# A change to a kernel

A Trainium2 kernel in raw Bass. Each change is traced through the code before it is run; then its result is given, and at the end why.

## The inputs

From the reference program:

~~~python
kernel_name = 'mk_gnn_resnorm_d2_gnn_r32_423d06'
~~~

The reference program's inputs, by name, type and shape:

~~~text
x: float32 [50000, 128]
src: int32 [50000]
dst: int32 [50000]
edge_attr_64: float32 [50000, 64]
L0_gnn_W_edge: float32 [128, 128]
L0_gnn_b_edge: float32 [128]
L0_gnn_W_agg: float32 [256, 128]
L0_gnn_b_agg: float32 [128]
L1_gnn_Wq: float32 [128, 128]
L1_gnn_bq: float32 [128]
L1_gnn_Wk: float32 [128, 128]
L1_gnn_bk: float32 [128]
L1_gnn_Wv: float32 [128, 128]
L1_gnn_bv: float32 [128]
L1_gnn_We: float32 [64, 128]
L1_gnn_Wskip: float32 [128, 128]
L1_gnn_bskip: float32 [128]
L1_gnn_g1: float32 [128]
L1_gnn_b1: float32 [128]
L1_gnn_g2: float32 [128]
L1_gnn_b2: float32 [128]
L1_gnn_Wf1: float32 [128, 512]
L1_gnn_bf1: float32 [512]
L1_gnn_Wf2: float32 [512, 128]
L1_gnn_bf2: float32 [128]
~~~

## The kernel

This version passes the check below. Parts that the changes do not touch are left out, as marked.

~~~python
import concourse.bass as bass
from concourse import mybir
from contextlib import ExitStack
F32 = mybir.dt.float32
BF16 = mybir.dt.bfloat16
I32 = mybir.dt.int32
ALU = mybir.AluOpType
ACT = mybir.ActivationFunctionType
AXX = mybir.AxisListType.X
P = 128
N = 50000
E = 50000
D = 128
ED = 64
H = 8
C = D // H
F = 4 * D
LAYERS = 3
T = 4
GR = T * P
NG = -(-N // GR)
NP = NG * GR
NT = NG * T
HALF = NG // 2
# ... lines 25 to 39 stand in the diff
        return
    eng.wait_ge(sem, base + count)
    if eng.engine == mybir.EngineType.SP:
        eng.nop(nofuse=True)
# ... lines 44 to 48 left out
def turns(eng, turn):
    def straight(n):
        def do(lag, step):
            if 0 <= n + lag < NG:
                step(n + lag, (n + lag) % 2, (n + lag) // 2)
        turn(do)
# ... lines 55 to 63 left out
def rows_of_group(t, g, width):
    return t[bass.ds(g * GR, GR), :].rearrange("(p k) f -> p (k f)", k=T)
class Core:
    def __init__(self, nc, ctx):
        self.nc, self.ctx = nc, ctx
# ... lines 69 to 75 stand in the diff
        self.kv_rows = dram("kv_rows", [NP, 2 * D], F32)
        self.q_rows = dram("q_rows", [NP, D], F32)
        self.skip_rows = dram("skip_rows", [NP, D], F32)
        self.x1_rows = dram("x1_rows", [NP, D], F32)
        self.same = ctx.enter_context(nc.sbuf_tensor("same", [P, NP], BF16))
# ... lines 81 to 87 stand in the diff
        self.not_earlier = ctx.enter_context(nc.sbuf_tensor("not_earlier", [P, P], BF16))
        self.ones = ctx.enter_context(nc.sbuf_tensor("ones", [P, P], BF16))
        self.digits = ctx.enter_context(nc.sbuf_tensor("digits", [P, LOW], BF16))
        self.bank = [ctx.enter_context(nc.psum_tensor(f"bank{b}", [P, 512], F32)) for b in range(8)]
# ... lines 92 to 95 left out
    def sem(self, name):
        self.sems.append(self.nc.alloc_semaphore(name=name))
        return self.sems[-1]
# ... lines 99 to 102 left out
FULL = E // (P * P) * P * P
NB = FULL // (P * P)
LOW, HIGH = 256, 256
assert NP <= LOW * HIGH and NB + 1 == T
def load_blocks(sp, tile, vec, count, shift, sem):
    mid = (count - FULL - shift) // P
    rest = count - FULL - shift - mid * P
    tail = "" if len(vec.shape) == 1 else " w"
    sp.dma_start(tile[:, 0:NB], vec[shift:shift + FULL].rearrange(f"(b j p){tail} -> j b p{tail}", b=NB, p=P)).then_inc(sem, 16)
    at = FULL + shift
# ... lines 113 to 116 left out
def make_identity(core):
    nc = core.nc
    done = core.sem("mask_step")
# ... lines 120 to 135 left out
def sort_by_window(core, dst, src, x, W_edge, b_edge, W_agg):
    nc, bank = core.nc, core.bank
    with ExitStack() as s:
        def sb(name, shape, dt=F32):
            return s.enter_context(nc.sbuf_tensor(name, shape, dt))
        def two(name, shape, dt=F32):
            return [sb(f"{name}{k}", shape, dt) for k in range(2)]
        src_i, dst_i, part_i = sb("so_src_i", [P, T, P], I32), sb("so_dst_i", [P, T, P], I32), [sb(f"so_part_i{k}", [P, T, P], I32) for k in range(3)]
        col_i, win_i = sb("so_col_i", [P, T, P], I32), sb("so_win_i", [P, T, P], I32)
        parts_f = [sb(f"so_parts_f{k}", [P, T, P]) for k in range(3)]
        table = sb("so_window_table", [P, NT])
# ... lines 147 to 163 stand in the diff
            return rows.rearrange("(c p r) f -> c p (r f)", c=CLEARS, p=P)[c]
        filled, loaded, bits_ok, col_ok, flt, tr, tab = (core.sem("so_" + x) for x in (
            "filled", "loaded", "bits", "columns", "floats", "transposed", "tables"))
        with nc.Block() as block:
            @block.sync
            def _(sp):
                sp.wait_ge(filled, 2)
# ... lines 171 to 203 left out
        hot, cnt, hist, scan_ok, base_ok = (core.sem("so_" + x) for x in ("onehots", "counted", "counts", "inclusive", "bases"))
        with nc.Block() as block:
            @block.vector
            def _(dve):
                nc.vector.memset(zeros[:, :], 0.0).then_inc(zero_ok, 1)
                def body(i):
                    for k in range(2):
# ... lines 211 to 215 left out
                        last.then_inc(hot, 1)
                halves(dve, body)
                dve.wait_ge(cnt, NG)
                nc.vector.tensor_copy(count[:, :], bank[0][0:1, 0:LOW]).then_inc(hist, 1)
                dve.wait_ge(hist, 1)
# ... lines 221 to 226 stand in the diff
                def body(i):
                    for k in range(2):
                        pe.wait_ge(hot, 2 * i + k + 1)
# ... lines 230 to 235 left out
        rank_hot, v_ok, v_read, pos_ok, int_ok, pay_ok = (core.sem("so_" + x) for x in (
# ... lines 237 to 239 left out
        with nc.Block() as block:
            @block.sync
            def _(sp):
                with nc.allow_non_contiguous_dma(reason="one bias value per partition"):
                    sp.dma_start(w_edge[:, :], W_edge).then_inc(w_in, 16)
                    sp.dma_start(w_agg[:, :], W_agg[0:D, :]).then_inc(w_in, 16)
                    sp.dma_start(bias_edge[:, :], b_edge.rearrange("(p a) -> p a", a=1)).then_inc(w_in, 16)
                for c in range(CLEARS):
                    sp.dma_start(clear_part(core.conv_rows, c), zeros[:, :]).then_inc(cleared, 16)
                def load_x(g, k, i):
# ... lines 250 to 252 left out
                    else:
                        sp.dma_start(x_rows[k][:, :], rows_of_group(x, g, D)).then_inc(x_in[k], 16)
                def store_h(g, k, i):
                    reached(sp, h0_ok, g + 1)
# ... lines 257 to 263 stand in the diff
                    do(-3, store_messages)
                turns(sp, step)
                for k in range(2):
                    sp.wait_ge(h0_st[k], 16 * HALF)
                    sp.wait_ge(m0_st[k], 16 * HALF)
                sp.wait_ge(cleared, CLEARS * 16)
            @block.vector
            def _(dve):
# ... lines 272 to 277 left out
                def pick(tiles):
                    def step(g, k, i):
                        for t in tiles:
# ... lines 281 to 284 left out
                            nc.vector.tensor_tensor_reduce(out=picked[:, :], in0=onehot[k][:, t, :], in1=V[t % 2], scale=1.0, scalar=0.0,
                                                           op0=ALU.mult, op1=ALU.add, accum_out=pos_f[k][:, t:t + 1]).then_inc(v_read, 1)
                    return step
                def positions(g, k, i):
# ... lines 289 to 304 stand in the diff
                for v in V:
                    nc.tensor.matmul(v, ones_row[:, :], base_row[:, :], start=True, stop=True)
                pe.wait_ge(w_in, 48)
                def ranks(tiles):
                    def step(g, k, i):
# ... lines 310 to 312 left out
                        for t in tiles:
                            first = isinstance(g, int) and g == 0
# ... lines 315 to 321 left out
                            nc.tensor.matmul(V[t % 2], core.earlier[:, :], onehot[k][:, t, :], start=False, stop=True,
                                             skip_group_check=True).then_inc(v_ok, 1)
# ... lines 324 to 330 left out
                def edge_product(g, k, i):
                    pe.wait_ge(h0_ok, g + 1)
                    reached(pe, u0_ok, g - 1)
# ... lines 334 to 340 stand in the diff
                    last.then_inc(m0_mm, 1)
                def step(do):
                    do(0, ranks((0, 1)))
                    do(0, turn_x)
                    do(-1, messages)
                    do(0, ranks((2, 3)))
                    do(0, edge_product)
                turns(pe, step)
            @block.scalar
            def _(act):
                act.wait_ge(w_in, 48)
                def payloads(g, k, i):
                    reached(act, moved[k], 64 * i)
                    nc.scalar.activation(pay[k][:, :, :], payload[:, bass.ds(g * T, T), :], ACT.Copy).then_inc(pay_ok, 1)
                def h_copy(g, k, i):
                    act.wait_ge(x_t, g + 1)
                    reached(act, h0_st[k], 16 * i)
                    reached(act, u0_mm, g - 1)
                    nc.scalar.activation(h_out[k][:, :], bank[k][:, :], ACT.Copy).then_inc(h0_ok, 1)
                def edge_relu(g, k, i):
# ... lines 361 to 370 stand in the diff
                def move(g, k, i):
                    pool.wait_ge(pay_ok, g + 1)
                    pool.wait_ge(int_ok, g + 1)
                    pool.nop(nofuse=True)
                    for t in range(T):
                        pool.indirect_dma_start(core.by_window, bass.IndirectOffsetOnAxis(ap=pos_i[k][:, t:t + 1], axis=0),
                                                pay[k][:, t, :], None, bounds_check=NP - 1, oob_is_err=False).then_inc(moved[k], 16)
                def step(do):
                    do(0, move)
# ... lines 380 to 382 left out
def window_tables(core):
    nc = core.nc
    with ExitStack() as s:
        def sb(nm, shape, dt):
# ... lines 387 to 416 stand in the diff
            for n, tile in enumerate((col_f, dst_f)):
                for b in range(T):
                    last = nc.tensor.transpose(core.bank[n][:, b * P:(b + 1) * P], tile[:, b, :], core.ident[:, :])
                last.then_inc(transposed, 1)
def index_tables(core, name, load):
    nc = core.nc
    with ExitStack() as s:
        def sb(nm, shape, dt):
            return s.enter_context(nc.sbuf_tensor(name + nm, shape, dt))
# ... lines 426 to 432 left out
        filled, loaded, float_ok, eq_ok, tabs, transposed, same_ok = (core.sem(name + x) for x in (
# ... lines 434 to 448 left out
        def _(dve):
# ... lines 450 to 462 left out
            nc.vector.scalar_tensor_tensor(out=end_f[:, :, :], in0=eq_f[:, :, :], scalar=float(FAR), in1=here_f[:, :, :],
                                           op0=ALU.mult, op1=ALU.add).then_inc(eq_ok, 1)
            for n in range(3):
                dve.wait_ge(transposed, n + 1)
                nc.vector.tensor_copy(tabs_sb[n][:, 0:NT], core.bank[n][:, 0:NT]).then_inc(tabs, 1)
        @block.tensor
        def _(pe):
            pe.wait_ge(float_ok, 3)
            for n, (tile, ready) in enumerate(((other_f, 2), (cap_f, 3), (end_f, 4))):
                pe.wait_ge(eq_ok, ready)
                for b in range(T):
                    last = nc.tensor.transpose(core.bank[n][:, b * P:(b + 1) * P], tile[:, b, :], core.ident[:, :])
# ... lines 475 to 512 stand in the diff
                with nc.allow_non_contiguous_dma(reason="one bias value per partition"):
                    sp.dma_start(w_edge[:, :], W_edge).then_inc(wts, 16)
                    sp.dma_start(w_agg_a[:, :], W_agg[0:D, :]).then_inc(wts, 16)
# ... lines 516 to 693 stand in the diff
    last.then_inc(chain, 1)
    dve.wait_ge(chain, at + 1)
    dve.nop(nofuse=True)
    for t in range(T):
        last = nc.vector.bn_aggr(moments[:, t, :], stats[:, t, :])
    return last
def inverse_deviation(nc, pool, chain, at, moments, eps_var, half, out):
    pool.nop(nofuse=True)
    nc.gpsimd.tensor_scalar(eps_var[:, :], moments[:, :, 1], EPS, None, ALU.add).then_inc(chain, 1)
    pool.wait_ge(chain, at + 1)
    return nc.gpsimd.tensor_tensor(out[:, :], eps_var[:, :], half[:, :], ALU.pow)
def project_nodes(core, x, w, b):
    nc, bank, ident = core.nc, core.bank, core.ident
    NPJ = 4 * D
    with ExitStack() as s:
        def sb(name, shape, dt=F32):
            return s.enter_context(nc.sbuf_tensor(name, shape, dt))
        def two(name, shape, dt=F32):
            return [sb(f"{name}{k}", shape, dt) for k in range(2)]
        weights, bias = sb("pn_weights", [D, NPJ]), sb("pn_bias", [P, NPJ])
        x_in, h_in = two("pn_x_in", [P, T, D]), two("pn_h_in", [D, GR])
# ... lines 715 to 720 left out
        wts, half_ok, same_in = core.sem("pn_weights_in"), core.sem("pn_half_ready"), core.sem("pn_flags_in")
# ... lines 722 to 753 left out
            def turn(do):
                do(0, store_x1)
                do(3, load)
                do(0, spread_flags)
                do(-1, store)
# ... lines 759 to 784 left out
            def turn(do):
                do(2, turn_h)
                do(0, turn_x1)
                do(-1, project)
# ... lines 789 to 795 left out
            def turn(do):
                do(0, x1_columns)
# ... lines 798 to 812 left out
            def turn(do):
                do(0, add_bias)
                do(1, power)
# ... lines 816 to 845 left out
            def turn(do):
                do(0, normalize)
                do(1, add_h)
                do(-1, add_biases)
            turns(dve, turn)
def attention(core, edge_attr, We):
    nc, bank, ident = core.nc, core.bank, core.ident
    with ExitStack() as s:
        def sb(name, shape, dt=F32):
            return s.enter_context(nc.sbuf_tensor(name, shape, dt))
        def two(name, shape, dt=F32):
            return [sb(f"{name}{k}", shape, dt) for k in range(2)]
# ... lines 858 to 867 left out
        inv, rows = sb("at_inv", [P, T * H]), two("at_rows", [P, T, D])
        attr_bank, e_bank, logit_bank, weight_bank, decay_bank, wv_bank, num_bank, den_bank = bank
        wts, setup, rest_in = core.sem("at_weights_in"), core.sem("at_setup"), core.sem("at_rest_in")
        g_in, a_in, sc_out = ([core.sem(f"at_{n}{k}") for k in range(2)] for n in ("gathered", "attr_in", "scattered"))
# ... lines 872 to 894 left out
            def turn(do):
                do(3, load)
# ... lines 897 to 980 left out
            def turn(do):
                do(-2, turn_weight)
                do(-2, expand_decay)
                do(-3, turn_back)
                do(-2, turn_weighted)
                do(0, turn_logits)
                do(1, edge_features)
# ... lines 988 to 1009 left out
            def turn(do):
                do(-2, decay_copy)
                do(0, breaks)
                do(0, logit_copy)
                do(1, attr_copy)
                do(-1, exponentials)
# ... lines 1016 to 1084 left out
            def turn(do):
                do(-2, weigh)
                do(-2, den_scan)
                do(0, edge_logits)
                do(-2, num_scan)
                do(-3, divide)
                do(-1, maxima)
            turns(dve, turn)
def feed_forward(core, w, out):
    nc, bank, ident = core.nc, core.bank, core.ident
    FC = F // P
    with ExitStack() as s:
        def sb(name, shape, dt=F32):
            return s.enter_context(nc.sbuf_tensor(name, shape, dt))
        def two(name, shape, dt=F32):
            return [sb(f"{name}{k}", shape, dt) for k in range(2)]
# ... lines 1101 to 1114 left out
        wts, half_ok = core.sem("ff_weights_in"), core.sem("ff_half_ready")
# ... lines 1116 to 1118 left out
        y_ok, xh_ok, xh_t, h_ok, f1, ge, f2, z_ok, z_t, dev_ok, xb_ok, v_ok, fin_ok = (core.sem("ff_" + n) for n in names)
# ... lines 1120 to 1147 left out
            def turn(do):
                do(4, load_y)
                do(0, load_x1)
                do(-4, store)
# ... lines 1152 to 1168 left out
                def step(g, k, i):
                    pool.wait_ge(mom_ok[m], g + 1)
                    reached(pool, used, g - 1)
                    inverse_deviation(nc, pool, pow_c[m], g, mom[m][k], epv[m][k], half, rstd[m][k]).then_inc(rstd_ok[m], 1)
                return step
            def turn(do):
                do(3, add_y)
                do(-2, power(2, fin_ok))
                do(-1, add_b2)
                do(2, power(0, xh_ok))
                do(-1, power(1, v_ok))
# ... lines 1180 to 1184 left out
                def step(g, k, i):
                    dve.wait_ge(mom_ok[m], g + 1)
                    dve.wait_ge(rstd_ok[m], g + 1)
                    reached(dve, used, g - 1)
                    dve.nop(nofuse=True)
                    nc.vector.scalar_tensor_tensor(out=shift[m][k][:, :], in0=mom[m][k][:, :, 0], scalar=-1.0, in1=rstd[m][k][:, :],
                                                   op0=ALU.mult, op1=ALU.mult).then_inc(shift_ok[m], 1)
# ... lines 1192 to 1225 left out
            def turn(do):
                do(1, mean_shift(0, xh_ok))
                do(-1, residual)
                do(-2, v_sum)
                do(2, y_moments)
                do(-1, z_deviation)
                do(-2, mean_shift(2, fin_ok))
# ... lines 1233 to 1249 left out
                def step(g, k, i):
                    if c == 0:
                        pe.wait_ge(h_ok, g + 1)
                    reached(pe, ge, FC * g + 1 if c == 3 else FC * (g - 1) + (FC if c == 0 else c + 1))
                    nc.tensor.matmul(hid_bank[c][:, :], w1[:, c * P:(c + 1) * P], h_c[k][:, :], start=True, stop=True).then_inc(f1, 1)
                return step
            def output(c):
                def step(g, k, i):
                    pe.wait_ge(ge, FC * g + c + 1)
                    if c == 0:
                        reached(pe, z_ok, g - 1)
                    product = nc.tensor.matmul(out_bank[k][:, :], w2[:, c, :], act_c[c][:, :], start=(c == 0), stop=(c == FC - 1))
                    if c == FC - 1:
                        product.then_inc(f2, 1)
# ... lines 1264 to 1284 left out
                def step(g, k, i):
                    act.wait_ge(f1, FC * g + c + 1)
                    if c == 0:
                        reached(act, f2, g)
                    nc.scalar.activation(act_c[c][:, :], hid_bank[c][:, :], ACT.Gelu, bias=bf1[:, c:c + 1]).then_inc(ge, 1)
# ... lines 1290 to 1313 left out
        core = Core(nc, ctx)
# ... lines 1315 to 1346 left out
~~~

## The check

Each version is built for the chip and then run in the instruction-level simulator with its race detector on. The run must end, and the outputs must be finite and agree with the reference within bounds. A version can fail by a data race, a semaphore race, a deadlock, NaN or inf, wrong values, a read of memory that it has not written, or a refusal by the build. The simulator fills memory that was never written with NaN and refuses most reads of bytes that still belong to an earlier tile.

## Change 1, to the kernel above

~~~diff
--- before.py
+++ after.py
@@ -25,15 +25,17 @@
 LAG = 4
 W = 2 * P
 NW = NP // W
-PAIR = 2
-NI = NT // PAIR
 RING = 4
+PARTS = 3
+TILES = 8
+HOTS = 4
+AHEAD = 4
 LAST = (N - (NG - 1) * GR) // T
 PAD_DST = 60000
 FAR = 65536
 BIG = 3.0e38
 EPS = 1e-5
-assert NI % RING == 0 and RING <= NW
+assert NW % RING == 0 and NT % TILES == 0 and AHEAD < TILES - 1
 assert NG % 2 == 0 and (N - (NG - 1) * GR) % T == 0 and N == E
 def reached(eng, sem, count, base=0):
     if isinstance(count, int) and count <= 0:
@@ -69,7 +71,7 @@
         def dram(name, shape, dt):
             return nc.dram_tensor(name, shape, dt, kind="Internal").ap()
         self.h_cols = dram("h_cols", [D, NP], F32)
-        self.msg_rows = [dram(f"msg_rows{k}", [NP, D], F32) for k in range(2)]
+        self.msg_rows = [dram(f"msg_rows{k}", [NP, PARTS * D], BF16) for k in range(2)]
         self.conv_rows = dram("conv_rows", [NP, D], F32)
         self.same_row = dram("same_row", [1, NP + 1], BF16)
         self.by_window = dram("by_window", [NP, 2], I32)
@@ -81,7 +83,7 @@
         self.other_idx = ctx.enter_context(nc.sbuf_tensor("other_idx", [P, NT], I32))
         self.node_idx = ctx.enter_context(nc.sbuf_tensor("node_idx", [P, NT], I32))
         self.end_idx = ctx.enter_context(nc.sbuf_tensor("end_idx", [P, NT], I32))
-        self.windows_done = ctx.enter_context(nc.sbuf_tensor("windows_done", [1, NI + 8], I32))
+        self.last_tile = ctx.enter_context(nc.sbuf_tensor("last_tile", [1, LOW + 8], I32))
         self.column = ctx.enter_context(nc.sbuf_tensor("column", [P, NT], F32))
         self.ident = ctx.enter_context(nc.sbuf_tensor("ident", [P, P], F32))
         self.earlier = ctx.enter_context(nc.sbuf_tensor("earlier", [P, P], BF16))
@@ -147,17 +149,19 @@
         payload = sb("so_payload", [P, NT, 2], I32)
         ones_col, ones_row = sb("so_ones_col", [P, 1], BF16), sb("so_ones_row", [1, P])
         zero_row = sb("so_zero_row", [P, LOW], BF16)
+        final, final_i, rest = sb("so_final", [1, LOW]), sb("so_final_i", [1, LOW], I32), sb("so_rest", [P, GR])
         count, incl, base_row = sb("so_count", [1, LOW]), sb("so_incl", [1, LOW]), sb("so_base", [1, LOW])
         onehot = two("so_onehot", [P, T, LOW], BF16)
         picked = sb("so_picked", [P, LOW])
         w_edge, w_agg, bias_edge = sb("so_w_edge", [D, D]), sb("so_w_agg", [D, D]), sb("so_b_edge", [D, 1])
         x_rows = two("so_x_rows", [P, GR])
-        h_out, msg_c, msg_out = two("so_h_out", [D, GR]), two("so_msg_cols", [D, GR]), two("so_msg_out", [P, GR])
+        h_out, msg_c, msg_out = two("so_h_out", [D, GR]), two("so_msg_cols", [D, GR]), two("so_msg_out", [P, T, PARTS, D], BF16)
         CLEARS = 14
         zeros = sb("so_zeros", [P, NP * D // (CLEARS * P)])
         w_in, zero_ok, cleared, x_t = (core.sem("so_" + n) for n in ("weights_in", "zeros_ready", "rows_cleared", "x_transposed"))
         h0_ok, u0_mm, u0_ok, m0_mm, m0_ok = (core.sem("so_" + n) for n in (
             "h0_ready", "u0_product", "u0_ready", "m0_product", "m0_ready"))
+        hi_ok, rest_ok, mid_ok = core.sem("so_hi_ready"), core.sem("so_rest_ready"), core.sem("so_mid_ready")
         x_in, h0_st, m0_st = ([core.sem(f"so_{n}{k}") for k in range(2)] for n in ("x_in", "h0_stored", "m0_stored"))
         pos_f, pos_i, pay = two("so_pos_f", [P, T]), two("so_pos_i", [P, T], I32), two("so_pay", [P, T, 2], I32)
         def clear_part(rows, c):
@@ -221,6 +225,13 @@
                 nc.vector.tensor_tensor_scan(incl[:, :], count[:, :], count[:, :], 0.0, ALU.add, ALU.bypass).then_inc(scan_ok, 1)
                 dve.wait_ge(scan_ok, 1)
                 nc.vector.tensor_tensor(base_row[:, :], incl[:, :], count[:, :], ALU.subtract).then_inc(base_ok, 1)
+                nc.vector.tensor_scalar(final[:, :], incl[:, :], -1.0, 0.0, ALU.add, ALU.max).then_inc(base_ok, 1)
+                dve.wait_ge(base_ok, 2)
+                nc.vector.tensor_copy(final_i[:, :], final[:, :]).then_inc(base_ok, 1)
+                nc.vector.memset(core.last_tile[:, :], 0).then_inc(base_ok, 1)
+                dve.wait_ge(base_ok, 4)
+                nc.vector.tensor_scalar(core.last_tile[0:1, 1:LOW + 1], final_i[:, :], P.bit_length() - 1, None,
+                                        ALU.logical_shift_right).then_inc(base_ok, 1)
             @block.tensor
             def _(pe):
                 nc.tensor.matmul(bank[0][0:1, 0:LOW], ones_col[:, :], zero_row[:, :], start=True, stop=True)
@@ -257,7 +268,8 @@
                     sp.dma_start(core.h_cols[:, bass.ds(g * GR, GR)], h_out[k][:, :]).then_inc(h0_st[k], 16)
                 def store_messages(g, k, i):
                     reached(sp, m0_ok, g + 1)
-                    sp.dma_start(rows_of_group(core.msg_rows[0], g, D), msg_out[k][:, :]).then_inc(m0_st[k], 16)
+                    sp.dma_start(rows_of_group(core.msg_rows[0], g, PARTS * D),
+                                 msg_out[k][:, :, :, :].rearrange("p t d f -> p (t d f)")).then_inc(m0_st[k], 16)
                 def step(do):
                     do(1, load_x)
                     do(0, store_h)
@@ -289,16 +301,21 @@
                     dve.wait_ge(v_read, T * g + T)
                     reached(dve, moved[k], 64 * i)
                     nc.vector.tensor_copy(pos_i[k][:, :], pos_f[k][:, :]).then_inc(int_ok, 1)
-                def message_copy(g, k, i):
-                    dve.wait_ge(m0_mm, g + 1)
-                    reached(dve, m0_st[k], 16 * i)
-                    nc.vector.tensor_copy(msg_out[k][:, :], bank[6 + k][:, :]).then_inc(m0_ok, 1)
+                def low_parts(g, k, i):
+                    rows, left = (z.rearrange("p (t f) -> p t f", t=T) for z in (bank[6 + k][:, :], rest[:, :]))
+                    dve.wait_ge(hi_ok, g + 1)
+                    reached(dve, m0_ok, g)
+                    nc.vector.tensor_tensor(left, rows, msg_out[k][:, :, 0, :], ALU.subtract).then_inc(rest_ok, 1)
+                    dve.wait_ge(rest_ok, g + 1)
+                    nc.vector.tensor_copy(msg_out[k][:, :, 1, :], left).then_inc(mid_ok, 1)
+                    dve.wait_ge(mid_ok, g + 1)
+                    nc.vector.tensor_tensor(msg_out[k][:, :, 2, :], left, msg_out[k][:, :, 1, :], ALU.subtract).then_inc(m0_ok, 1)
                 def step(do):
                     do(0, pick((0, 1)))
                     do(1, onehots)
                     do(0, pick((2, 3)))
                     do(0, positions)
-                    do(-2, message_copy)
+                    do(-2, low_parts)
                 turns(dve, step)
             @block.tensor
             def _(pe):
@@ -334,7 +351,7 @@
                     nc.tensor.matmul(bank[2 + k][:, :], w_edge[:, :], h_out[k][:, :], start=True, stop=True).then_inc(u0_mm, 1)
                 def messages(g, k, i):
                     pe.wait_ge(u0_ok, g + 1)
-                    reached(pe, m0_ok, g - 1)
+                    reached(pe, rest_ok, g - 1)
                     for t in range(T):
                         last = nc.tensor.matmul(bank[6 + k][:, t * P:(t + 1) * P], msg_c[k][:, t * P:(t + 1) * P], w_agg[:, :],
                                                 start=True, stop=True)
@@ -361,10 +378,15 @@
                     act.wait_ge(u0_mm, g + 1)
                     reached(act, m0_mm, g - 1)
                     nc.scalar.activation(msg_c[k][:, :], bank[2 + k][:, :], ACT.Relu, bias=bias_edge[:, 0:1]).then_inc(u0_ok, 1)
+                def hi_part(g, k, i):
+                    act.wait_ge(m0_mm, g + 1)
+                    reached(act, m0_st[k], 16 * i)
+                    nc.scalar.activation(msg_out[k][:, :, 0, :], bank[6 + k][:, :].rearrange("p (t f) -> p t f", t=T), ACT.Copy).then_inc(hi_ok, 1)
                 def step(do):
                     do(0, payloads)
                     do(0, h_copy)
                     do(0, edge_relu)
+                    do(-1, hi_part)
                 turns(act, step)
             @block.gpsimd
             def _(pool):
@@ -387,30 +409,22 @@
             return s.enter_context(nc.sbuf_tensor("wt_" + nm, shape, dt))
         pair_i = sb("pair_i", [P, T, P, 2], I32)
         col_f, dst_f = sb("col_f", [P, T, P], F32), sb("dst_f", [P, T, P], F32)
-        ends = sb("ends", [1, NI], I32)
-        filled, loaded, float_ok, transposed, tabs, ends_in = (core.sem("wt_" + x) for x in (
-            "filled", "loaded", "floats", "transposed", "tables", "ends_in"))
+        filled, loaded, float_ok, transposed, tabs = (core.sem("wt_" + x) for x in (
+            "filled", "loaded", "floats", "transposed", "tables"))
         block = s.enter_context(nc.Block())
         @block.sync
         def _(sp):
             sp.wait_ge(filled, 1)
             load_blocks(sp, pair_i, core.by_window, NP, 0, loaded)
-            with nc.allow_non_contiguous_dma(reason="one number of every W edges"):
-                sp.dma_start(ends[:, :], core.by_window.rearrange("(u e) w -> u e w", u=NI)[:, PAIR * P - 1, 0].rearrange("(a u) -> a u", a=1)).then_inc(ends_in, 16)
         @block.vector
         def _(dve):
             nc.vector.memset(pair_i[:, :, :, :], 0).then_inc(filled, 1)
-            nc.vector.memset(core.windows_done[:, :], 0).then_inc(tabs, 1)
             dve.wait_ge(loaded, 32)
             nc.vector.tensor_copy(col_f[:, :, :], pair_i[:, :, :, 0]).then_inc(float_ok, 1)
             nc.vector.tensor_copy(dst_f[:, :, :], pair_i[:, :, :, 1]).then_inc(float_ok, 1)
             dve.wait_ge(transposed, 2)
             nc.vector.tensor_copy(core.column[:, :], core.bank[0][:, 0:NT]).then_inc(tabs, 1)
             nc.vector.tensor_copy(core.other_idx[:, 0:NT], core.bank[1][:, 0:NT]).then_inc(tabs, 1)
-            dve.wait_ge(ends_in, 16)
-            dve.wait_ge(tabs, 1)
-            nc.vector.tensor_scalar(core.windows_done[0:1, 1:NI + 1], ends[0:1, :], W.bit_length() - 1, None,
-                                    ALU.logical_shift_right).then_inc(tabs, 1)
         @block.tensor
         def _(pe):
             pe.wait_ge(float_ok, 2)
@@ -475,38 +489,48 @@
                 last.then_inc(transposed, 1)
 def message_passing(core, W_edge, b_edge, W_agg, b_agg):
     nc, bank = core.nc, core.bank
-    agg_bank, edge_bank, msg_bank = bank[0][:, 0:W], bank[1][:, 0:W], bank[2][:, 0:W]
+    agg_bank, edge_bank, msg_bank = ([bank[2 * n + k][:, 0:W] for k in range(2)] for n in range(3))
     with ExitStack() as s:
         def sb(name, shape, dt=F32):
             return s.enter_context(nc.sbuf_tensor(name, shape, dt))
         w_edge, w_agg_a, w_agg_h = sb("mp_w_edge", [D, D]), sb("mp_w_agg_a", [D, D]), sb("mp_w_agg_h", [D, D])
         bias_edge, bias_agg = sb("mp_b_edge", [D, 1]), sb("mp_b_agg", [D, 1])
-        places, first_col = sb("mp_places", [P, W]), sb("mp_first_col", [P, NW])
-        gathered = [sb(f"mp_gathered{r}", [P, PAIR, D]) for r in range(RING)]
-        edge_hot = [sb(f"mp_edge_hot{k}", [P, PAIR, W]) for k in range(2)]
-        next_hot = sb("mp_next_hot", [P, PAIR, W])
-        h_in, h_out = sb("mp_h_in", [D, RING * W]), sb("mp_h_out", [D, RING * W])
-        msg_c, msg_out = sb("mp_msg_cols", [D, W]), sb("mp_msg_out", [P, RING * W])
-        wts = core.sem("mp_weights_in")
-        g_in, h_ld, h_st, m_st = ([core.sem(f"mp_{n}{r}") for r in range(RING)] for n in (
-            "gathered", "h_loaded", "h_stored", "m_stored"))
-        tabs_ok, edge_hot_ok, next_hot_ok = core.sem("mp_place_tables"), core.sem("mp_edge_hots"), core.sem("mp_next_hots")
-        edge_mm, win_mm, h_in_ok = core.sem("mp_edge_added"), core.sem("mp_window_opened"), core.sem("mp_h_in")
-        h_ok, u_ok, m_ok = core.sem("mp_h_ready"), core.sem("mp_u_ready"), core.sem("mp_m_ready")
-        u_mm, m_mm = core.sem("mp_u_product"), core.sem("mp_m_product")
-        h_free, m_free = core.sem("mp_h_slot_free"), core.sem("mp_m_slot_free")
-        def layer_work(eng, edge, node):
-            with eng.Fori(0, NI // RING) as j:
+        first_col = sb("mp_first_col", [P, NW])
+        gathered = sb("mp_gathered", [P, TILES * PARTS * D], BF16)
+        tile_hot = sb("mp_tile_hot", [P, HOTS * W], BF16)
+        edge_hot = [sb(f"mp_edge_hot{k}", [P, W], BF16) for k in range(2)]
+        h_in, h_out = ([sb(f"mp_h_{n}{r}", [D, W]) for r in range(RING)] for n in ("in", "out"))
+        msg_c = [sb(f"mp_msg_cols{k}", [D, W]) for k in range(2)]
+        rest = sb("mp_rest", [P, W])
+        msg_out = [sb(f"mp_msg_out{r}", [P, 2, PARTS, D], BF16) for r in range(RING)]
+        wts, tabs_ok = core.sem("mp_weights_in"), core.sem("mp_place_tables")
+        h_ld, h_st, m_st = ([core.sem(f"mp_{n}{r}") for r in range(RING)] for n in ("h_loaded", "h_stored", "m_stored"))
+        g_in = [core.sem(f"mp_gathered{r}") for r in range(TILES)]
+        tile_in, tile_hot_ok, edge_hot_ok = core.sem("mp_tile_in"), core.sem("mp_tile_hots"), core.sem("mp_edge_hots")
+        tile_mm, win_mm = core.sem("mp_tile_added"), core.sem("mp_block_summed")
+        h_ok, u_mm, u_ok, m_mm = core.sem("mp_h_ready"), core.sem("mp_u_product"), core.sem("mp_u_ready"), core.sem("mp_m_product")
+        hi_ok, rest_ok, mid_ok, m_ok = core.sem("mp_hi_ready"), core.sem("mp_rest_ready"), core.sem("mp_mid_ready"), core.sem("mp_m_ready")
+        def blocks(eng, turn):
+            def straight(n):
+                def do(lag, step):
+                    if 0 <= n + lag < NW:
+                        step(n + lag, (n + lag) % RING, (n + lag) // RING)
+                turn(do)
+            for n in range(-1, RING):
+                straight(n)
+            with eng.Fori(1, NW // RING - 1) as j:
                 for r in range(RING):
-                    i = RING * j + r
-                    done = eng.value_load(core.windows_done[0:1, bass.ds(i, 1)], min_val=0, max_val=NW - 1)
-                    due = eng.value_load(core.windows_done[0:1, bass.ds(i + 1, 1)], min_val=0, max_val=NW - 1)
-                    edge(i, j, r, done)
-                    with eng.If(done < due):
-                        with eng.Fori(done, due) as n:
-                            node(n, i, r)
-        def slot(n):
-            return (n % RING) * W if isinstance(n, int) else (n & (RING - 1)) * W
+                    turn(lambda lag, step: step(RING * j + r + lag, (r + lag) % RING, j + (r + lag) // RING))
+            for n in range(NW - RING, NW + 3):
+                straight(n)
+        def edge_tiles(eng, n, more):
+            lo = eng.value_load(core.last_tile[0:1, bass.ds(n, 1)], min_val=0, max_val=NT - 1)
+            hi = eng.value_load(core.last_tile[0:1, bass.ds(n + 1, 1)], min_val=0, max_val=NT - 1)
+            def further():
+                with eng.If(lo < hi):
+                    with eng.Fori(lo, hi) as i:
+                        more(i)
+            return lo, further
         with nc.Block() as block:
             @block.sync
             def _(sp):
@@ -516,178 +540,148 @@
                     sp.dma_start(w_agg_h[:, :], W_agg[D:2 * D, :]).then_inc(wts, 16)
                     sp.dma_start(bias_edge[:, :], b_edge.rearrange("(p a) -> p a", a=1)).then_inc(wts, 16)
                     sp.dma_start(bias_agg[:, :], b_agg.rearrange("(p a) -> p a", a=1)).then_inc(wts, 16)
-                sp.sem_inc(h_free, RING)
-                sp.sem_inc(m_free, RING)
-                loads, h_stores, m_stores = [0] * RING, [0] * RING, [0] * RING
                 for layer in range(LAYERS):
+                    wins, turns_done = layer * NW, layer * (NW // RING)
                     to = core.msg_rows[(layer + 1) % 2]
                     def load(n):
-                        r = n % RING
-                        loads[r] += 1
-                        sp.dma_start(h_in[:, r * W:(r + 1) * W], core.h_cols[:, n * W:(n + 1) * W]).then_inc(h_ld[r], 16)
-                    def loaded(n):
-                        sp.wait_ge(h_ld[n % RING], 16 * loads[n % RING])
-                        sp.sem_inc(h_in_ok, 1)
+                        sp.dma_start(h_in[n % RING][:, :], core.h_cols[:, n * W:(n + 1) * W]).then_inc(h_ld[n % RING], 16)
                     def store_h(n):
-                        r = n % RING
-                        h_stores[r] += 1
-                        reached(sp, h_ok, 1 + layer * NW + n + 1)
-                        sp.dma_start(core.h_cols[:, n * W:(n + 1) * W], h_out[:, r * W:(r + 1) * W]).then_inc(h_st[r], 16)
+                        reached(sp, h_ok, wins + n + 1)
+                        sp.dma_start(core.h_cols[:, n * W:(n + 1) * W], h_out[n % RING][:, :]).then_inc(h_st[n % RING], 16)
                     def store_messages(n):
-                        r = (n + 2) % RING
-                        m_stores[r] += 1
-                        reached(sp, m_ok, 1 + layer * (NW + 2) + n + 3)
+                        reached(sp, m_ok, wins + n + 1)
                         rows = to[n // 2 * GR:n // 2 * GR + GR, :].rearrange("(p k) f -> p k f", k=T)[:, n % 2 * 2:n % 2 * 2 + 2, :]
-                        sp.dma_start(rows, msg_out[:, r * W:(r + 1) * W].rearrange("p (k f) -> p k f", k=2)).then_inc(m_st[r], 16)
-                    for r in range(RING):
-                        if h_stores[r]:
-                            sp.wait_ge(h_st[r], 16 * h_stores[r])
+                        sp.dma_start(rows, msg_out[n % RING][:, :, :, :].rearrange("p k d f -> p k (d f)")).then_inc(m_st[n % RING], 16)
+                    if layer:
+                        for r in range(RING):
+                            sp.wait_ge(h_st[r], 16 * turns_done)
                     for n in range(RING - 1):
                         load(n)
-                    for n in range(RING - 2):
-                        loaded(n)
-                    for n in range(NW + 2):
+                    for n in range(NW + 3):
                         if n + RING - 1 < NW:
-                            if n:
-                                reached(sp, win_mm, layer * NW + n)
+                            reached(sp, win_mm, wins + n)
                             load(n + RING - 1)
-                        if n + RING - 2 < NW:
-                            loaded(n + RING - 2)
                         if n < NW:
                             store_h(n)
-                        if layer < LAYERS - 1:
-                            if n >= 2:
-                                store_messages(n - 2)
-                                if n >= 4:
-                                    sp.wait_ge(m_st[(n - 2) % RING], 16 * m_stores[(n - 2) % RING])
-                            if 2 <= n:
-                                sp.sem_inc(m_free, 1)
-                        if 2 <= n:
-                            sp.wait_ge(h_st[(n - 2) % RING], 16 * h_stores[(n - 2) % RING])
-                            sp.sem_inc(h_free, 1)
-                    if layer < LAYERS - 1:
-                        for r in range(RING):
-                            sp.wait_ge(m_st[r], 16 * m_stores[r])
-                        sp.sem_inc(m_free, 2)
+                        if layer < LAYERS - 1 and n >= 3:
+                            store_messages(n - 3)
+                for r in range(RING):
+                    sp.wait_ge(h_st[r], 16 * LAYERS * (NW // RING))
             @block.gpsimd
             def _(pool):
-                stores = [0] * RING
                 for layer in range(LAYERS):
                     if layer:
-                        for n in range(NW):
-                            stores[(n + 2) % RING] += 1
                         for r in range(RING):
-                            pool.wait_ge(m_st[r], 16 * stores[r])
-                    for i in range(NI):
-                        r = i % RING
-                        reached(pool, edge_mm, 2 + layer * NI + i - RING + 2 if layer or i >= RING else 0)
-                        for c in range(PAIR):
-                            at = i * PAIR + c
-                            pool.indirect_dma_start(gathered[r][:, c, :], None, core.msg_rows[layer % 2],
-                                                    bass.IndirectOffsetOnAxis(ap=core.other_idx[:, at:at + 1], axis=0)).then_inc(g_in[r], 16)
+                            pool.wait_ge(m_st[r], 16 * layer * (NW // RING))
+                    for i in range(NT + AHEAD):
+                        if i < NT:
+                            if i >= TILES:
+                                pool.wait_ge(tile_mm, HOTS + layer * (NT - 1) + i - TILES + 1)
+                            r = i % TILES
+                            pool.indirect_dma_start(gathered[:, r * PARTS * D:(r + 1) * PARTS * D], None, core.msg_rows[layer % 2],
+                                                    bass.IndirectOffsetOnAxis(ap=core.other_idx[:, i:i + 1], axis=0)).then_inc(g_in[r], 16)
+                        if i >= AHEAD:
+                            at = i - AHEAD
+                            pool.wait_ge(g_in[at % TILES], 16 * (layer * (NT // TILES) + at // TILES + 1))
+                            pool.sem_inc(tile_in, 1)
             @block.tensor
             def _(pe):
                 pe.wait_ge(wts, 5 * 16)
                 for layer in range(LAYERS):
-                    edges, wins, turn, last = layer * NI, layer * NW, layer * (NI // RING), layer == LAYERS - 1
-                    def add_pair(r, hots):
-                        for c in range(PAIR):
-                            product = nc.tensor.matmul(agg_bank, gathered[r][:, c, :], hots[:, c, :], start=False, stop=True, skip_group_check=True)
+                    wins, extra, turns_done, last = layer * NW, layer * (NT - 1), layer * (NW // RING), layer == LAYERS - 1
+                    def add_tile(k, i, hot):
+                        at = (i % TILES if isinstance(i, int) else i & (TILES - 1)) * (PARTS * D)
+                        for d in range(PARTS):
+                            product = nc.tensor.matmul(agg_bank[k], gathered[:, bass.ds(at + d * D, D)], hot, start=False, stop=True,
+                                                       skip_group_check=True)
                         return product
-                    def edge(i, j, r, done):
-                        pe.wait_ge(g_in[r], 32 * (turn + j + 1))
-                        pe.wait_ge(edge_hot_ok, edges + i + 1)
-                        add_pair(r, edge_hot[r % 2]).then_inc(edge_mm, 1)
-                    def messages(n):
-                        pe.wait_ge(u_ok, 1 + layer * (NW + 1) + n)
-                        pe.wait_ge(m_ok, 1 + layer * (NW + 2) + n)
+                    def open_block(n, r, j):
+                        pe.wait_ge(h_ld[r], 16 * (turns_done + j + 1))
+                        reached(pe, h_ok, wins + n - 1)
+                        nc.tensor.matmul(agg_bank[r % 2], w_agg_h[:, :], h_in[r][:, :], start=True, stop=True)
+                    def sum_edges(n, r, j):
+                        def more(i):
+                            pe.wait_ge(tile_in, layer * NT + i + 2)
+                            pe.wait_ge(tile_hot_ok, extra + i + 1)
+                            add_tile(r % 2, i + 1, tile_hot[:, bass.ds((i & (HOTS - 1)) * W, W)]).then_inc(tile_mm, 1)
+                        lo, further = edge_tiles(pe, n, more)
+                        if isinstance(n, int) and n == 0:
+                            pe.wait_ge(tile_in, layer * NT + 1)
+                        pe.wait_ge(edge_hot_ok, wins + n + 1)
+                        add_tile(r % 2, lo, edge_hot[r % 2][:, :])
+                        further()
+                        pe.sem_inc(win_mm, 1)
+                    def edge_product(n, r, j):
+                        pe.wait_ge(h_ok, wins + n + 1)
+                        nc.tensor.matmul(edge_bank[r % 2], w_edge[:, :], h_out[r][:, :], start=True, stop=True).then_inc(u_mm, 1)
+                    def messages(n, r, j):
+                        pe.wait_ge(u_ok, wins + n + 1)
+                        reached(pe, rest_ok, wins + n - 1)
                         for c in range(2):
-                            product = nc.tensor.matmul(msg_bank[:, c * P:(c + 1) * P], msg_c[:, c * P:(c + 1) * P], w_agg_a[:, :],
+                            product = nc.tensor.matmul(msg_bank[r % 2][:, c * P:(c + 1) * P], msg_c[r % 2][:, c * P:(c + 1) * P], w_agg_a[:, :],
                                                        start=True, stop=True)
                         product.then_inc(m_mm, 1)
-                    def edge_product(n):
-                        pe.wait_ge(h_ok, 1 + layer * NW + n)
-                        nc.tensor.matmul(edge_bank, w_edge[:, :], h_out[:, bass.ds(slot(n + RING - 1), W)], start=True, stop=True).then_inc(u_mm, 1)
-                    def open_window(n):
-                        pe.wait_ge(h_in_ok, wins + n + 1)
-                        return nc.tensor.matmul(agg_bank, w_agg_h[:, :], h_in[:, bass.ds(slot(n), W)], start=True, stop=True)
-                    def node(n, i, r):
+                    def turn(do):
+                        do(0, sum_edges)
+                        do(1, open_block)
                         if not last:
-                            messages(n)
-                            edge_product(n)
-                        pe.wait_ge(h_ok, 1 + wins + n + 1)
-                        open_window(n + 1)
-                        pe.wait_ge(next_hot_ok, layer * (NW - 1) + n + 1)
-                        add_pair(r, next_hot).then_inc(win_mm, 1)
-                    if layer:
-                        pe.wait_ge(h_ok, 1 + wins)
-                    open_window(0).then_inc(win_mm, 1)
-                    layer_work(pe, edge, node)
-                    if not last:
-                        messages(NW - 1)
-                        edge_product(NW - 1)
-                        messages(NW)
-                        edge_product(NW)
-                        messages(NW + 1)
+                            do(-1, edge_product)
+                            do(-2, messages)
+                    blocks(pe, turn)
             @block.scalar
             def _(act):
                 act.wait_ge(wts, 5 * 16)
-                act.wait_ge(tabs_ok, 5)
                 for layer in range(LAYERS):
-                    edges, wins, last = layer * NI, layer * NW, layer == LAYERS - 1
-                    def close_window(n, i):
-                        act.wait_ge(edge_mm, 2 + edges + i + 1)
+                    wins, turns_done, last = layer * NW, layer * (NW // RING), layer == LAYERS - 1
+                    def close_block(n, r, j):
                         act.wait_ge(win_mm, wins + n + 1)
-                        act.wait_ge(h_free, wins + n + 1)
-                        nc.scalar.activation(h_out[:, bass.ds(slot(n), W)], agg_bank, ACT.Relu, bias=bias_agg[:, 0:1]).then_inc(h_ok, 1)
-                    def message_rows(n):
-                        act.wait_ge(m_mm, layer * (NW + 2) + n + 1)
-                        act.wait_ge(m_free, layer * (NW + 2) + n + 1)
-                        nc.scalar.activation(msg_out[:, bass.ds(slot(n), W)], msg_bank, ACT.Copy).then_inc(m_ok, 1)
-                    def edge_relu(n):
-                        act.wait_ge(u_mm, layer * (NW + 1) + n + 1)
-                        act.wait_ge(m_mm, layer * (NW + 2) + n + 1)
-                        nc.scalar.activation(msg_c[:, :], edge_bank, ACT.Relu, bias=bias_edge[:, 0:1]).then_inc(u_ok, 1)
-                    def node(n, i, r):
-                        close_window(n, i)
+                        reached(act, h_st[r], 16 * (turns_done + j))
+                        nc.scalar.activation(h_out[r][:, :], agg_bank[r % 2], ACT.Relu, bias=bias_agg[:, 0:1]).then_inc(h_ok, 1)
+                    def edge_relu(n, r, j):
+                        act.wait_ge(u_mm, wins + n + 1)
+                        nc.scalar.activation(msg_c[r % 2][:, :], edge_bank[r % 2], ACT.Relu, bias=bias_edge[:, 0:1]).then_inc(u_ok, 1)
+                    def hi_part(n, r, j):
+                        act.wait_ge(m_mm, wins + n + 1)
+                        reached(act, m_st[r], 16 * (turns_done + j))
+                        nc.scalar.activation(msg_out[r][:, :, 0, :], msg_bank[r % 2].rearrange("p (k f) -> p k f", k=2), ACT.Copy).then_inc(hi_ok, 1)
+                    def turn(do):
+                        do(0, close_block)
                         if not last:
-                            message_rows(n)
-                            edge_relu(n)
-                    layer_work(act, lambda i, j, r, done: None, node)
-                    close_window(NW - 1, NI - 1)
-                    if not last:
-                        message_rows(NW - 1)
-                        edge_relu(NW - 1)
-                        message_rows(NW)
-                        edge_relu(NW)
-                        message_rows(NW + 1)
+                            do(-1, edge_relu)
+                            do(-2, hi_part)
+                    blocks(act, turn)
             @block.vector
             def _(dve):
-                nc.vector.tensor_copy(places[:, :], core.digits[:, :]).then_inc(tabs_ok, 1)
                 nc.vector.tensor_scalar(first_col[:, :], core.digits[:, 0:NW], float(W), None, ALU.mult).then_inc(tabs_ok, 1)
-                nc.vector.memset(h_out[:, :], 0.0).then_inc(h_ok, 1)
-                nc.vector.memset(msg_c[:, :], 0.0).then_inc(u_ok, 1)
-                nc.vector.memset(msg_out[:, :], 0.0).then_inc(m_ok, 1)
-                dve.sem_inc(edge_mm, 2)
-                dve.wait_ge(h_ok, 1)
-                dve.wait_ge(u_ok, 1)
-                dve.wait_ge(m_ok, 1)
-                dve.sem_inc(tabs_ok, 3)
-                dve.wait_ge(tabs_ok, 5)
+                dve.sem_inc(tile_mm, HOTS)
+                dve.wait_ge(tabs_ok, 1)
                 for layer in range(LAYERS):
-                    edges, wins = layer * NI, layer * NW
-                    def hots(to, i, window):
-                        for c in range(PAIR):
-                            made = nc.vector.tensor_scalar(to[:, c, :], places[:, :], first_col[:, bass.ds(window, 1)],
-                                                           core.column[:, bass.ds(PAIR * i + c, 1)], ALU.add, ALU.is_equal)
-                        return made
-                    def edge(i, j, r, done):
-                        dve.wait_ge(edge_mm, edges + i + 1)
-                        hots(edge_hot[r % 2], i, done).then_inc(edge_hot_ok, 1)
-                    def node(n, i, r):
-                        dve.wait_ge(win_mm, wins + n + 1)
-                        hots(next_hot, i, n + 1).then_inc(next_hot_ok, 1)
-                    layer_work(dve, edge, node)
+                    wins, extra, last = layer * NW, layer * (NT - 1), layer == LAYERS - 1
+                    def hot(to, n, i):
+                        return nc.vector.tensor_scalar(to, core.digits[:, :], first_col[:, bass.ds(n, 1)], core.column[:, bass.ds(i, 1)],
+                                                       ALU.add, ALU.is_equal)
+                    def hots(n, r, j):
+                        def more(i):
+                            dve.wait_ge(tile_mm, extra + i + 1)
+                            hot(tile_hot[:, bass.ds((i & (HOTS - 1)) * W, W)], n, i + 1).then_inc(tile_hot_ok, 1)
+                        lo, further = edge_tiles(dve, n, more)
+                        reached(dve, win_mm, wins + n - 1)
+                        hot(edge_hot[r % 2][:, :], n, lo).then_inc(edge_hot_ok, 1)
+                        further()
+                    def low_parts(n, r, j):
+                        rows, left = msg_bank[r % 2].rearrange("p (k f) -> p k f", k=2), rest[:, :].rearrange("p (k f) -> p k f", k=2)
+                        dve.wait_ge(hi_ok, wins + n + 1)
+                        reached(dve, m_ok, wins + n)
+                        nc.vector.tensor_tensor(left, rows, msg_out[r][:, :, 0, :], ALU.subtract).then_inc(rest_ok, 1)
+                        dve.wait_ge(rest_ok, wins + n + 1)
+                        nc.vector.tensor_copy(msg_out[r][:, :, 1, :], left).then_inc(mid_ok, 1)
+                        dve.wait_ge(mid_ok, wins + n + 1)
+                        nc.vector.tensor_tensor(msg_out[r][:, :, 2, :], left, msg_out[r][:, :, 1, :], ALU.subtract).then_inc(m_ok, 1)
+                    def turn(do):
+                        do(1, hots)
+                        if not last:
+                            do(-2, low_parts)
+                    blocks(dve, turn)
 def norm_stats(nc, dve, chain, at, rows, stats, moments):
     for t in range(T):
         last = nc.vector.bn_stats(stats[:, t, :], rows[:, t, :])
~~~

### Trace

1. Hunks in order.
 - Constants: `PAIR` and `NI` go; `PARTS=3`, `TILES=8`, `HOTS=4`, `AHEAD=4` come.
 - `Core`: `msg_rows` becomes BF16 with 384 columns; `last_tile` [1, 264] replaces `windows_done`.
 - Sort: `final`, `final_i`, `rest`, BF16 `msg_out`; semaphores `hi_ok`, `rest_ok`, `mid_ok`; `base_ok` rises to 5; banks 6 and 7 are read by ScalarE, then VectorE.
 - `window_tables`: `ends` and its DMA go.
 - `message_passing`: agg banks 0/1, edge 2/3, msg 4/5; eight gather slots, four tile hots, two edge hots; `tile_in`, `tile_mm`, `win_mm`; loops go by block.

2. Constants. NG=98, NP=50176, NT=392, NW=196. 196%4=0, 392%8=0 and 4<7, so the assert holds. `blocks` runs n=-1..3, then `Fori(1, 48)` for n=4..191, then 192..198. At r=0 and lag -2 the Fori gives slot 2 and turn j-1, which matches `straight`.

3. `last_tile`. `base_ok` gets 1 from `base_row` and 2 from `final`. `wait_ge(base_ok, 2)` precedes the read of `final`; `wait_ge(base_ok, 4)` covers both `final_i` and the memset before the shift. Entry n+1 is (incl[n]-1)>>7. If the 176 pad edges lay above window 195, entry 196 would be 49999>>7=390, and `layer * (NT - 1)` would be one too many. The removed code resolves this: it took edge 50175 as the end of pair 195, shifted its column by 8, and loaded it as `due` with maximum 195. A larger due would have run `node` past its end. So the pads sort into window 195, incl[195]=50176, and the entry is 391=NT-1. The count agrees.

4. Message split in the sort. `hi_part` waits for `m0_mm` and for the old store; `low_parts` waits for `hi_ok`, then `m0_ok >= g` guards `rest`. The three DVE operations are chained by `rest_ok` and `mid_ok`. Part 2 needs no more PSUM, so `reached(pe, rest_ok, g - 1)` frees bank 6+k; the ScalarE read came before it. Each VectorE operation has at most one PSUM input, and the narrow writes go to SBUF. At PE step n, `messages(n-1)` needs rest n-3, made in DVE step n-1, so no cycle forms.

5. Space. In the sort, `msg_out` grows by 2048 bytes, `rest` adds 2048, and `final` plus `final_i` add 2048. The total is not formed here. The gather ring is 8*384*2=6144 bytes, and most old ring buffers are replaced at equal size.

6. Gather ring. Tile 8 overwrites tile 0 after `tile_mm >= 4+1`, when tile 1 has been added. Tile 0 can be a `lo` tile only before tile 1 is added, and matmuls complete in order. Tile 391 waits for 4+384, so slot 7 (tile 383) is free. At layer 1, `m_st` on all rings comes after every earlier sum. Does `AHEAD` block? Tile t is announced at i=t+4, which needs only tile t-3 added. It closes.

7. Tile hots. Index i waits for `tile_mm >= extra+i+1`; with 4 given first, indices up to i-4 are done and slot i&3 is free. At layer 1, i=0 waits for 392, which covers indices 0..387 only, while slot 0 last held index 388. Is that open? DVE first ran `low_parts(195)` of layer 0, which waits for `hi_ok`, which follows `m_mm` from a matmul issued after all sums. It closes.

8. Other banks. `edge_product(m)` reuses its bank after `messages(m-2)`, which had waited for `u_ok` of m-2. `edge_relu(n)` rewrites `msg_c[r % 2]` after `u_mm` n+1, a matmul later than `messages(n-2)`. `messages` waits for `rest_ok`. These increments are attached to the producing instructions.

9. Who signals that an agg bank is complete? `sum_edges` ends with

 `add_tile(r % 2, lo, edge_hot[r % 2][:, :])`
 `further()`
 `pe.sem_inc(win_mm, 1)`

 The `lo` products carry no increment. The extra products increment `tile_mm`, but PE does not wait for it here. The increment of `win_mm` is a separate semaphore instruction. The Trainium skill's PSUM page says that such sequencer instructions wait for earlier instructions only to be dispatched, and that an increment on one is not a completion signal.

10. Does a consumer have another edge? `close_block(n)` waits for `win_mm >= wins+n+1` and, once the slot has been used, `h_st[r]`, a store of four blocks earlier. It then reads `agg_bank[r % 2]`. For n=0, layer 0: PE opens bank 0 and issues three matmuls from tile 0 plus the extras. `win_mm` becomes 1 while the last product may still be writing bank 0, and ScalarE reads bank 0. That is a PE write and a ScalarE read of one bank and its quadrants with nothing ordering them. If lo equals hi, there is not even a `tile_mm` increment.

11. Might an earlier wait on PE cover it? `tile_in`, `tile_hot_ok` and `edge_hot_ok` all precede the products and concern their inputs. `open_block(n+1)` comes after the increment. The other bare increments differ: `pool.sem_inc(tile_in, 1)` follows `pool.wait_ge(g_in[...])`, and `dve.sem_inc(tile_mm, HOTS)` publishes only free slots. So this one stays open.

12. The same signal guards other reuse. `reached(dve, win_mm, wins + n - 1)` lets DVE rewrite `edge_hot` of block n-2. `reached(sp, win_mm, wins + n)` lets SP load over `h_in` of block n-1, whose matmul was issued a block earlier. For `edge_hot`, block n-1's `sum_edges` comes after the block in question, so that distance is longer than for the agg bank.

13. Progress. DVE `hots(n+1)` may need PE in block n+1; PE turn n needs rest results only through block n-4, made in DVE turn n-2. ScalarE turn n needs `m_mm` of n-2 from PE turn n. No cycle appears.

14. Values. Columns and digits up to 255 are exact in BF16 and compared in fp32; three BF16 parts carry a message to fp32 level. The bank's group opens with `start=True` and the rest add onto it. Nothing is off.

15. Weighing. Counts, rings and table values hold. The one unordered pair is the last matmul into the agg bank against the ScalarE ReLU of `close_block`, first met at layer 0, block 0. How the builder lowers `sem_inc` on the tensor queue is not shown; if it drained the engine, the version would pass. By the stated rule it does not signal completion, so the forecast is a data race on PSUM.

Verdict before the run: it fails with a data race (chance of passing: 42 in 100).

### Result

The version failed with a data race.

~~~text
PsumBankConflict: PSUM bank conflict (core 0): Activation READ(bank0) and the earlier PE WRITE(bank0) both use PSUM bank 0, partitions 0-31, and nothing orders them: the earlier instruction is PE instruction #2477 and engine Activation is only synchronized with PE instructions through #2470.
Prior Instruction I-13435 :  PE Matmult out=[dt.float32@bank0_set:[[512, 128], [1, 256]]] in=[dt.bfloat16@mp_tile_hot_set:R[PE_tmp_13411][[1024, 128], [1, 256]], dt.bfloat16@mp_gathered_set:R[PE_tmp_13433][[3072, 128], [1, 128]]] start_tensor_calc=False stop_tensor_calc=True tile_size=(128, 128) tile_position=(0, 0)  update:S[mp_tile_added]++1
Current Instruction I-17093 : ACT Activation wait:S[mp_block_summed]>=1 out=[dt.float32@mp_h_out0_set:[[256, 128], [1, 256]]] in=[dt.float32@bank0_set:[[512, 128], [1, 256]], dt.float32@mp_b_agg_set:[[1, 128], [1, 1]], 1, 0] func=ActivationFunctionType.Relu  update:S[mp_h_ready]++1
~~~

## Trying a fix

Steps 9 and 10 found this fault: the ReLU of `close_block` in the message waits only for `mp_block_summed>=1`, the bare `pe.sem_inc(win_mm, 1)`, while PE #2477, an extra product whose increment goes to `mp_tile_added`, still writes bank 0; ScalarE is ordered only through #2470.

~~~diff
--- before.py
+++ after.py
@@ -609,7 +609,6 @@
                             pe.wait_ge(tile_in, layer * NT + 1)
                         pe.wait_ge(edge_hot_ok, wins + n + 1)
-                        add_tile(r % 2, lo, edge_hot[r % 2][:, :])
+                        add_tile(r % 2, lo, edge_hot[r % 2][:, :]).then_inc(win_mm, 1)
                         further()
-                        pe.sem_inc(win_mm, 1)
                     def edge_product(n, r, j):
                         pe.wait_ge(h_ok, wins + n + 1)
@@ -633,7 +632,9 @@
                 act.wait_ge(wts, 5 * 16)
                 for layer in range(LAYERS):
-                    wins, turns_done, last = layer * NW, layer * (NW // RING), layer == LAYERS - 1
+                    wins, extra, turns_done, last = layer * NW, layer * (NT - 1), layer * (NW // RING), layer == LAYERS - 1
                     def close_block(n, r, j):
+                        hi = act.value_load(core.last_tile[0:1, bass.ds(n + 1, 1)], min_val=0, max_val=NT - 1)
                         act.wait_ge(win_mm, wins + n + 1)
+                        act.wait_ge(tile_mm, HOTS + extra + hi)
                         reached(act, h_st[r], 16 * (turns_done + j))
                         nc.scalar.activation(h_out[r][:, :], agg_bank[r % 2], ACT.Relu, bias=bias_agg[:, 0:1]).then_inc(h_ok, 1)
~~~

`win_mm` now rides on the last `lo` product, which also covers `edge_hot` and `h_in` reuse. The extras up to `hi` have raised `tile_mm` to `HOTS + extra + hi`, so ScalarE waits for both kinds of product, and `lo == hi` is covered. PE order and gather-slot counts stay unchanged, and no cycle appears. New risks are the ScalarE table load with its register-valued wait, and a later fault hidden by this early one. A pass is more likely. Chance of passing: 83 in 100.

The patched version passed the check.

The pass confirms that the two hunks together order the PE writes of an agg bank before `close_block` reads it; neither hunk was tested alone, and the patched version was not run on a chip. The patch cures the fault. The loops, rings and block order of the change stay; it gives up only that ScalarE can run `close_block` without a table load and a second wait. The bound is exactly the extras through `hi`, so later products are not awaited.

## Why change 1 failed

The rule that decides the case is on the Trainium skill's PSUM page: an increment on a trailing sequencer instruction is not a completion signal, while one attached to the matmul is.

The kernel before the change was protected by `add_pair(r, next_hot).then_inc(win_mm, 1)` and the attached `edge_mm`, and `close_window` waited for both.

A chip would be exposed too (not run): the same page gives PSUM_COLLISION, status 1004 and wrong read data for such an overlap.

The trace in hindsight. Step 9 decided it, and step 10 rightly named the bank, the reader and layer 0, block 0. Step 12 is false in one sentence, and steps 5, 14 and 15 each hold a smaller slip.

Step 12: "so that distance is longer than for the agg bank". `hots(n)` waits for `wins + n - 1`, which block n-2's own increment meets. Where lo equals hi, that increment directly follows the last `edge_hot` product, so the distance is the same. The patched version lacks this gap, since `win_mm` now rides on the last `lo` product, which is the last one that reads `edge_hot`. Step 15's "The one unordered pair" falls with it: in the last layer, where DVE runs no `low_parts`, and for the first blocks of the other layers, the rewrite of `edge_hot` could hang on the same unattached increment. From block 4 on in those other layers, `low_parts(n-4)` comes before `hots(n)` and waits, through `hi_ok` and `m_mm`, for a matmul issued after the sums of block n-2.

Step 5 says that most old ring buffers are replaced at equal size. `h_in` and `h_out` are, but `gathered` and `msg_out` each grow from 4096 to 6144 bytes per partition. Step 14 counts the columns among the values up to 255 that are exact in BF16. `core.column` is F32 and is compared with `digits` plus `first_col`, a multiple of 256, so only the digits need to be exact in BF16. Neither slip changes the verdict.

The doubt in step 15 about the lowering of `sem_inc` is settled for the checker: it did not drain PE. Step 3 inferred the place of the pad edges from removed code, not from printed sort lines. The message tested nothing about steps 6 and 7; the pass of the patched version, which keeps those rings and counts, agrees with them.

To carry over. When a change gathers a variable number of matmuls behind one signal, check that every matmul, the last one above all, is covered by an increment that the reader waits for, attached to a matmul or to a drain issued after them; a bare `sem_inc` on the tensor queue, with no covering PE wait or drain before it, does not show that PSUM is written or that the operands have been read.
